# A change to a kernel

A Trainium2 kernel in raw Bass. Each change is traced through the code before it is run; then its result is given, and at the end why.

## The inputs

The reference program's inputs, by name, type and shape:

~~~text
x: float32 [32, 128, 128]
ctx_768: float32 [32, 120, 96]
g_xattn: float32 [2]
g_ffn: float32 [2]
L0_xattn_Wq: float32 [128, 128]
L0_xattn_bq: float32 [128]
L0_xattn_Wk: float32 [96, 128]
L0_xattn_bk: float32 [128]
L0_xattn_Wv: float32 [96, 128]
L0_xattn_bv: float32 [128]
L0_xattn_Wo: float32 [128, 128]
L0_xattn_bo: float32 [128]
L0_ffn_gate_w: float32 [64, 128]
L0_ffn_gate_bias: float32 [64]
L0_ffn_eg_w: float32 [64, 64, 128]
L0_ffn_eu_w: float32 [64, 64, 128]
L0_ffn_ed_w: float32 [64, 128, 64]
L0_ffn_sg_w: float32 [128, 128]
L0_ffn_su_w: float32 [128, 128]
L0_ffn_sd_w: float32 [128, 128]
L1_xattn_Wq: float32 [128, 1024]
L1_xattn_Wk: float32 [96, 1024]
L1_xattn_Wv: float32 [96, 1024]
L1_xattn_Wo: float32 [1024, 128]
L1_xattn_bo: float32 [128]
L1_ffn_g1: float32 [128]
L1_ffn_g2: float32 [128]
L1_ffn_w_down: float32 [128, 64]
L1_ffn_wq: float32 [64, 64]
L1_ffn_wk: float32 [64, 64]
L1_ffn_wv: float32 [64, 64]
L1_ffn_w_up: float32 [64, 128]
L1_ffn_router_w: float32 [128, 8]
L1_ffn_w1: float32 [8, 128, 256]
L1_ffn_w2: float32 [8, 256, 128]
L1_ffn_w3: float32 [8, 128, 256]
~~~

## The kernel

This version passes the check below. Parts that the changes do not touch are left out, as marked.

~~~python
from contextlib import ExitStack, contextmanager
import numpy as np
import concourse.bass as bass
from concourse import mybir
F32 = mybir.dt.float32
F32R = mybir.dt.float32r
F16 = mybir.dt.float16
BF16 = mybir.dt.bfloat16
I32 = mybir.dt.int32
ALU = mybir.AluOpType
ACT = mybir.ActivationFunctionType
AX = mybir.AxisListType
P = 128
NB = 32
NQ = NB // 4
D = 128
# ... lines 17 to 19 left out
HG = 4
NG = H // HG
# ... lines 22 to 25 left out
E0, I0 = 64, 64
E1, I1 = 8, 256
LAT = 64
def wait(eng, sem, count):
    if isinstance(count, int) and count <= 0:
        return
    eng.wait_ge(sem, count)
# ... lines 33 to 40 left out
def keep_low(eng, low, x, high):
    return eng.tensor_tensor(low.bitcast(F32R), x, high, ALU.subtract)
def split_product(pe, out, w, x, start=True, stop=True):
    pe.matmul(out, w[0].bitcast(F32R), x[0].bitcast(F32R), start=start, stop=False)
    pe.matmul(out, w[1].bitcast(F32R), x[0].bitcast(F32R), start=False, stop=False)
    return pe.matmul(out, w[0].bitcast(F32R), x[1].bitcast(F32R), start=False, stop=stop)
def build(nc, x, ctxT, gx, gf, w, consts, out, stop_after=99):
    top = ExitStack()
    with top:
        def sb(name, shape, dt=F32, ctx=top):
            return ctx.enter_context(nc.sbuf_tensor(name, shape, dt))
        in_use = []
        def sem(name):
            in_use.append(nc.alloc_semaphore(name))
            return in_use[-1]
# ... lines 56 to 59 left out
        banks = top.enter_context(nc.psum_tensor("bank", [P, 8, 512], F32))
        bank = [banks[:, i, :] for i in range(8)]
        X = sb("X", [P, NB, D])
        XC = sb("XC", [P, NB, D])
        stat = sb("stat", [P, 4, NB])
        ident = sb("ident", [P, P])
# ... lines 66 to 72 left out
        small = {}
# ... lines 74 to 84 left out
        b_combD = nc.dram_tensor("b_comb", (E0, NB * P), F32, kind="Internal").ap()
        e_combD = nc.dram_tensor("e_comb", (E1, NB * P), F32, kind="Internal").ap()
# ... lines 87 to 100 left out
        def load(eng, dst, src, s):
            eng.dma_start(dst, src).then_inc(s, 16)
            if s is s_load:
                loads.append(1)
# ... lines 105 to 108 left out
            def sync(sp):
                for q in range(4):
                    load(sp, X[:, 8 * q:8 * q + 8, :], x[8 * q:8 * q + 8].rearrange("b t d -> t b d"), s_xload)
                load(sp, ident[:], consts["ident"], s_load)
                load(sp, headsel[:], consts["headsel"], s_load)
                load(sp, maxsel[:], consts["maxsel"], s_load)
                load(sp, rope[:], consts["rope"], s_load)
                load(sp, causal[:], consts["causal"], s_load)
                load(sp, causalT[:], consts["causalT"], s_load)
                load(sp, wkT[:], w["c_wkT"].rearrange("(h p) e -> p h e", p=C_DH), s_load)
                load(sp, wqT[:], w["c_wqT"].rearrange("(h p) d -> p h d", p=C_DH), s_load)
                load(sp, c_wo[:], w["c_wo"].rearrange("(j p) d -> p j d", p=P), s_load)
                for t, name in ((bo1, "c_bo"), (bv0, "a_bv"), (gb0, "a_gbias")):
                    load(sp, t[:], w[name].partition_broadcast(P), s_load)
            @staticmethod
            def scalar(act):
                load(act, gates[:, 0:2], gx.partition_broadcast(P), s_load)
                load(act, gates[:, 2:4], gf.partition_broadcast(P), s_load)
                load(act, bo0[:], w["a_bo"].partition_broadcast(P), s_load)
                for name in small_names:
                    load(act, small[name][:], w[name], s_load)
                act.wait_ge(s_load, all_loads)
                act.activation(tg[:], gates[:], ACT.Tanh).then_inc(s_tg, 1)
                for g in range(NG):
                    act.wait_ge(s_mt, g + 1)
                    act.activation(mT[:, HG * g:HG * g + HG, :], bank[g][0:DC, :].rearrange("p (h d) -> p h d", h=HG),
                                   ACT.Copy, scale=C_DH ** -0.5)
# ... lines 136 to 164 left out
        def stats(tag, bias=None, second=False, src=X, setup=None):
# ... lines 166 to 237 left out
            def __init__(self, tag, ctx, banks, gain=None, lookahead=1):
                self.xn = [sb(f"{tag}_xn{i}", [P, 4, D], ctx=ctx) for i in range(2)]
                self.xs = [sb(f"{tag}_xs{i}", [P, 512], ctx=ctx) for i in range(2)]
                self.banks, self.gain = banks, gain
                self.s_scaled = sem(tag + "_scaled")
                self.s_turned = sem(tag + "_turned")
                self.s_xs = sem(tag + "_xs")
                self.s_used = sem(tag + "_xs_used")
# ... lines 246 to 264 left out
        def quads_ahead(eng, before, body, most=2):
# ... lines 266 to 279 left out
        def attend_both_ways(tag, ctx, Q, K, V, nk, wo, dst, sums=None):
# ... lines 281 to 346 left out
            with nc.Block() as block:
# ... lines 348 to 401 left out
                def _(pe):
# ... lines 403 to 407 left out
                    def score_phase(t, v, groups, bt, vt, turned):
# ... lines 409 to 412 left out
                        for qp, kp in ((0, 0), (0, 1), (1, 0)):
# ... lines 414 to 419 left out
                            if has(bt):
                                for g in turned:
                                    rows = group_rows(g)
# ... lines 423 to 426 left out
                    def shift(u, groups):
                        for g in groups:
                            rows = group_rows(g)
# ... lines 430 to 485 left out
                def _(act):
# ... lines 487 to 496 left out
                    def body(t, v):
# ... lines 498 to 502 left out
                        if has(t - 1):
                            act.wait_ge(s_mt, t)
                            wait(act, s_shB, t - 2)
                            for h in range(HG):
                                i = act.activation(mrow[1 - u][:, h, :].bitcast(F32R), side_b[:, 0:P], ACT.Copy,
                                                   scale=maxsel[:, h:h + 1])
# ... lines 509 to 524 left out
                def _(dve):
# ... lines 526 to 543 left out
                    def body(t, v):
# ... lines 545 to 565 left out
                        if has(t):
# ... lines 567 to 569 left out
                            parts = mz[u][:].rearrange("p (g c) -> p g c", g=NG)
# ... lines 571 to 604 left out
        K = [sb(f"a_K_{part}", [P, NB * P], ctx=att) for part in ("high", "low")]
        V = sb("a_V", [NKV, NB * D], ctx=att)
        own = ExitStack()
# ... lines 608 to 623 left out
        with nc.Block() as block:
# ... lines 625 to 661 left out
            def _(act):
                def body(q, u, ahead):
# ... lines 664 to 670 left out
                    act.activation(qt[u][:], q_b[u][:], ACT.Identity, scale=A_SCALE, bias=small["a_bq"][:, 0:1],
                                   accum_out=sums[:, bass.ds(NQ + q, 1)]).then_inc(s_qcopy, 1)
                quads_ahead(act, lambda: norm.copy(act, 0, 0), body, 1)
            @block.vector
            def _(dve):
# ... lines 676 to 679 left out
                def body(q, u, ahead):
                    dve.wait_ge(s_k, q + 1)
                    wait(dve, s_klow, q - 1)
                    dve.tensor_scalar(kt[u][:, :, 0:NKV], k_b[u][:, 0:4 * NKV].rearrange("p (b k) -> p b k", b=4),
                                      small["a_bk"][:, 0:1], None, ALU.add).then_inc(s_kcopy, 1)
# ... lines 685 to 692 left out
                    keep_high(dve, Q[0][:, bass.ds(q * 512, 512)], qt[u][:]).then_inc(s_qhigh, 1)
                quads_ahead(dve, before, body)
        own.close()
        own = ExitStack()
        attend_both_ways("a_att", own, Q, K, V, NKV, small["a_wo"], X, sums)
        own.close()
# ... lines 699 to 711 stand in the diff
            gu = [sb(f"{tag}_gu{i}", [P, 512], ctx=own) for i in range(2)]
            hid = [sb(f"{tag}_hid{i}", [P, 512], ctx=own) for i in range(2)]
            hid_high = [sb(f"{tag}_hid_high{i}", [P, 512], ctx=own) for i in range(4)]
            hid_low = [sb(f"{tag}_hid_low{i}", [P, 512], ctx=own) for i in range(4)]
            gate_b, up_b, down_b = bank[0:4], bank[4:6], bank[6:8]
            s_w = [sem(f"{tag}_weights{i}") for i in range(2)]
# ... lines 718 to 722 left out
            s_gu = sem(tag + "_gated")
            s_wh = sem(tag + "_weights_high")
            s_wl = sem(tag + "_weights_split")
# ... lines 726 to 744 left out
            def unit(gr, c, k, per=1):
                return gr * (32 // per) + c * (4 // per) + k // per
# ... lines 747 to 763 stand in the diff
                            for r in range(2):
                                rows = combD[bass.ds(gr * 8 + half * 4, 4), c * 512:(c + 1) * 512]
                                sp.dma_start(comb[k][64 * r:64 * r + 64],
                                             rows.rearrange("(u r) t -> r u t", r=2)[r].partition_broadcast(64))\
                                    .then_inc(s_c[k], 16)
                        else:
                            sp.dma_start(comb[k][:], combD[bass.ds(gr * 2 + half, 1), c * 512:(c + 1) * 512]
                                         .partition_broadcast(P)).then_inc(s_c[k], 16)
                    def group(gr, wb, last=False):
                        for c in range(NQ):
# ... lines 774 to 783 stand in the diff
                        with stepped(sp, 2, groups - 2, 2) as gr:
                            group(gr, 0)
                            group(gr + 1, 1)
                    group(groups - 2, 0)
# ... lines 788 to 804 stand in the diff
                        for j in range(8):
                            n = unit(gr, c, j)
                            pool.wait_ge(s_hh, n + 1)
                            wait(pool, s_d, n - 3)
                            keep_low(pool, hid_low[j % 4][:], hid[j % 2][:], hid_high[j % 4][:]).then_inc(s_h, 1)
# ... lines 810 to 813 left out
                def _(pe):
                    def down(gr, c, k, wb):
# ... lines 816 to 821 left out
                        split_product(pe, down_b[(k // 4) % 2][:], [t[:, u * D:(u + 1) * D] for t in wds[wb]],
                                      (hid_high[k % 4][:], hid_low[k % 4][:]), start=(u == 0),
                                      stop=(u == 3)).then_inc(s_d, 1)
                    def pair(gr, c, wb, before, prepare=False):
                        for j in range(8):
                            n = unit(gr, c, j)
# ... lines 828 to 834 stand in the diff
                            wait(pe, s_gu, n - 1)
                            split_product(pe, up_b[j % 2][:], [t[:, u * P:(u + 1) * P] for t in wus[wb]],
                                          x_parts).then_inc(s_u, 1)
                            if j >= 3:
                                down(gr, c, j - 3, wb)
# ... lines 840 to 845 left out
                def _(act):
                    def high_hidden(n, k):
                        act.wait_ge(s_p, n + 1)
                        wait(act, s_d, n - 3)
                        act.activation(hid_high[k % 4][:].bitcast(F32R), hid[k % 2][:], ACT.Copy).then_inc(s_hh, 1)
                    def pair(gr, c, wb, before, prepare=False):
                        for j in range(8):
                            n = unit(gr, c, j)
                            act.wait_ge(s_g, n + 1)
                            act.activation(gate_b[j % 4][:], gate_b[j % 4][:], ACT.Silu).then_inc(s_silu, 1)
# ... lines 856 to 860 left out
                def _(dve):
                    def add(gr, c, k):
# ... lines 863 to 868 left out
                        dve.tensor_tensor(y, down_b[(k // 4) % 2][:], y, ALU.add).then_inc(s_y, 1)
                    def pair(gr, c, wb, before, prepare=False):
                        for j in range(8):
                            n = unit(gr, c, j)
                            dve.wait_ge(s_u, n + 1)
                            if j % 2 == 0:
                                dve.wait_ge(s_c[j // 2], (gr * 8 + c + 2) * 8 * per)
                            wait(dve, s_p, n - 1)
                            dve.tensor_tensor(gu[j % 2][:], up_b[j % 2][:], comb[j // 2][:, (j % 2) // share, :],
                                              ALU.mult).then_inc(s_gu, 1)
                            dve.wait_ge(s_gu, n + 1)
                            dve.wait_ge(s_silu, n + 1)
                            wait(dve, s_h, n - 1)
                            dve.tensor_tensor(hid[j % 2][:], gate_b[j % 4][:], gu[j % 2][:], ALU.mult).then_inc(s_p, 1)
                            if prepare and j % 2 == 1 and j < 6:
# ... lines 884 to 891 stand in the diff
                    add(groups - 1, NQ - 2, 7)
            own.close()
        def add_experts(tag, YT, gate, store):
# ... lines 895 to 900 left out
            with nc.Block() as block:
                @block.scalar
                def _(act):
                    def body(q, u):
                        wait(act, s_t, q - 1)
                        act.activation(ys[u][:], YT[:, bass.ds(q * 512, 512)], ACT.Copy,
                                       scale=gate).then_inc(s_ys, 1)
# ... lines 908 to 918 left out
                def _(dve):
                    def body(q, u):
                        dve.wait_ge(s_t, q + 1)
                        d = X[:, bass.ds(q * 4, 4), :].rearrange("p b d -> p (b d)")
                        dve.tensor_tensor(d, bank[u][:], d, ALU.add).then_inc(s_x, 1)
                    over_quads(dve, body)
                if store:
                    @block.sync
                    def _(sp):
                        def body(q, u):
                            sp.wait_ge(s_x, q + 1)
                            sp.dma_start(out[bass.ds(q * 4, 4)].rearrange("b t d -> t b d"),
                                         X[:, bass.ds(q * 4, 4), :]).then_inc(s_st, 16)
# ... lines 932 to 935 left out
        def pad_top(pool, t, first, total, last_sem):
# ... lines 937 to 955 stand in the diff
            s_root = sem(tag + "_root_set")
            s_rs = sem(tag + "_rstd")
            s_shift = sem(tag + "_shift_ready")
            s_scaled = sem(tag + "_scaled")
# ... lines 960 to 963 left out
            s_logit = sem(tag + "_logits")
            s_cb = sem(tag + "_comb_ready")
            s_ct = sem(tag + "_comb_turned")
            s_cc = sem(tag + "_comb_copied")
            turn_b = bank[0:2]
            logits = [bank[2 + i][:, 0:4 * ne] for i in range(2)]
# ... lines 970 to 988 stand in the diff
                        for b in range(4 * q, 4 * q + 4):
                            i = dve.bn_stats(bn[:, b, :], src[:, b, :])
                        i.then_inc(s_bn, 1)
                    def gather_stats(q):
                        dve.wait_ge(s_bn, q + 1)
                        for b in range(4 * q, 4 * q + 4):
                            i = dve.bn_aggr(mv[:, b, :], bn[:, b, :])
                        i.then_inc(s_mv, 1)
                    def variance(q):
# ... lines 998 to 1004 stand in the diff
                            dve.tensor_tensor(shift[:, part], mv[:, part, 0], mv[:, part, 0], ALU.mult).then_inc(s_shift, 1)
                    def mean_square(q):
                        part = slice(4 * q, 4 * q + 4)
                        if not centred:
# ... lines 1009 to 1015 stand in the diff
                            gather_stats(t - 1)
                        if 0 <= t - 2 < NQ:
# ... lines 1018 to 1023 stand in the diff
                    pool.memset(root[:], -0.5).then_inc(s_root, 1)
                    pool_setup(pool)
                    pool.wait_ge(s_root, 1)
                    def roots(q):
# ... lines 1028 to 1036 stand in the diff
                        chunk = slice(q * 512, q * 512 + 512)
# ... lines 1038 to 1066 stand in the diff
                        act.wait_ge(s_turned, q + 1)
                        act.activation(XT[0][:, q * 512:q * 512 + 512].bitcast(F32R), turn_b[u][:], ACT.Copy,
                                       **kw).then_inc(s_xhigh, 1)
                        wait(act, s_xt, q - 1)
# ... lines 1071 to 1080 stand in the diff
                        if 0 <= t - 1 < NQ:
# ... lines 1082 to 1092 stand in the diff
                        u = q % 2
# ... lines 1094 to 1100 stand in the diff
                        pe.wait_ge(s_xs, q + 1)
                        wait(pe, s_scored, q - 1)
                        for j in range(4):
                            i = pe.matmul(logits[u][:, j * ne:(j + 1) * ne], xs[u][:, j * P:(j + 1) * P], gateT[:],
                                          start=True, stop=True)
                        i.then_inc(s_logit, 1)
                    def turn_comb(q):
                        u = q % 2
                        pe.wait_ge(s_cb, q + 1)
                        pe.wait_ge(s_xs, NQ)
                        wait(pe, s_cc, q - 1)
                        for k in range(turns):
                            i = pe.transpose(turned_comb[u][:, k * P:(k + 1) * P],
                                             comb[q][:].rearrange("p j e -> p (j e)")[:, k * P:(k + 1) * P], ident[:])
                        i.then_inc(s_ct, 1)
                    for t in range(NQ + 1):
                        if t < NQ:
# ... lines 1118 to 1130 stand in the diff
                self.eng, self.s, self.n = eng, s, start
            def carried(self, i):
# ... lines 1133 to 1136 left out
                self.n = self.n + 1
                self.eng.wait_ge(self.s, self.n)
# ... lines 1139 to 1145 stand in the diff
        gs = sb("b_gs", [P, 4, G0 + 4], ctx=own)
        gr_ = sb("b_gr", [P, 4, G0 + 4], ctx=own)
        g8 = sb("b_g8", [P, 4, 8], ctx=own)
        ms = sb("b_ms", [P, 4, E0 + 2], ctx=own)
        mr = sb("b_mr", [P, 4, E0 + 2], ctx=own)
        m8 = sb("b_m8", [P, 4, 8], ctx=own)
        cw = [sb(f"b_cw{i}", [P, 4, E0], ctx=own) for i in range(NQ)]
        ssum = sb("b_ssum", [P, NQ, 4], ctx=own)
        s_sig = sem("b_sigmoid")
# ... lines 1155 to 1158 left out
        def b_scores(logits, s_logit, s_cb):
            def dve_scores(dve):
                chain = Chain(dve, s_bv, 0)
                dve.wait_ge(s_pad, 2)
                for q in range(NQ):
# ... lines 1164 to 1182 left out
                    chain(dve.scalar_tensor_tensor(cw[q][:], mr[:, :, 0:E0], -BIG, ms[:, :, 0:E0], ALU.is_equal, ALU.mult))
                    chain(dve.tensor_reduce(ssum[:, q, :], cw[q][:], AX.X, ALU.add))
                    chain(dve.tensor_scalar(ssum[:, q, :], ssum[:, q, :], 1e-8, None, ALU.add))
                    dve.reciprocal(ssum[:, q, :], ssum[:, q, :]).then_inc(s_rc, 1)
            def act_scores(act, q):
# ... lines 1188 to 1205 stand in the diff
        sh_low = [sb(f"sh_hid_low{i}", [P, 512], ctx=own) for i in range(2)]
        sh_w = [[sb(f"sh_w{i}_{part}", [P, P], ctx=own) for part in ("high", "low")] for i in range(3)]
        s_swh = sem("sh_weights_high")
        s_swl = sem("sh_weights_split")
        s_gu = sem("sh_gate_up")
        s_sil = sem("sh_gate_up_stored")
        s_shp = sem("sh_product")
        s_shh = sem("sh_hidden_high")
        s_shl = sem("sh_hidden_split")
        s_sd = sem("sh_down")
# ... lines 1216 to 1222 stand in the diff
                    for k in range(3):
                        keep_high(pool, sh_w[k][0][:], cls.weights[k][:]).then_inc(s_swh, 1)
                        pool.wait_ge(s_swh, k + 1)
                        keep_low(pool, sh_w[k][1][:], cls.weights[k][:], sh_w[k][0][:]).then_inc(s_swl, 1)
                if 0 <= t < NQ:
                    u = t % 2
                    pool.wait_ge(s_sil, t + 1)
                    pool.tensor_tensor(sh_up[u][:], sh_up[u][:], sh_gate[u][:], ALU.mult).then_inc(s_shp, 1)
                if 0 <= t - 1 < NQ:
                    u = (t - 1) % 2
                    pool.wait_ge(s_shh, t)
                    keep_low(pool, sh_low[u][:], sh_up[u][:], sh_high[u][:]).then_inc(s_shl, 1)
            @classmethod
# ... lines 1236 to 1248 stand in the diff
                    return
# ... lines 1250 to 1275 stand in the diff
        if stop_after == 2:
            return dump()
        stats("c_stat", bias=bo1)
        att = ExitStack()
        XT = [sb(f"c_XT_{part}", [P, NB * P], ctx=att) for part in ("high", "low")]
        own = ExitStack()
        norm = Norm("cn", own, bank[0:2])
        s_xhigh = sem("cn_high")
        with nc.Block() as block:
# ... lines 1285 to 1288 left out
            def _(act):
                def body(q, u):
                    act.wait_ge(norm.s_turned, q + 1)
                    act.activation(XT[0][:, bass.ds(q * 512, 512)].bitcast(F32R), bank[u][:], ACT.Copy).then_inc(s_xhigh, 1)
                over_quads(act, body)
            @block.vector
            def _(dve):
                def low(q, u):
                    dve.wait_ge(s_xhigh, q + 1)
                    chunk = bass.ds(q * 512, 512)
                    keep_low(dve, XT[1][:, chunk], bank[u][:], XT[0][:, chunk]).then_inc(norm.s_xs, 1)
# ... lines 1300 to 1309 left out
        own = ExitStack()
        def parts(name, shape, count=None):
            if count is None:
                return [sb(f"{name}_{part}", shape, ctx=own) for part in ("high", "low")]
# ... lines 1314 to 1322 left out
        shift = sb("c_shift", [P, 8, HG], ctx=own)
# ... lines 1324 to 1326 left out
        key_b, side_b, score_b, turn_b, out_b = bank[0], bank[1], bank[2:4], bank[4:6], bank[6:8]
        s_cs = [sem(f"c_ctx_loaded{i}") for i in range(2)]
        s_wh = sem("c_weights_high")
        s_wl = sem("c_weights_split")
# ... lines 1331 to 1337 left out
        s_shift = sem("c_shift_ready")
# ... lines 1339 to 1358 left out
        with nc.Block() as block:
# ... lines 1360 to 1471 left out
            def _(act):
                act.wait_ge(s_vzero, 1)
                def slot(bb, j):
# ... lines 1475 to 1488 left out
                    if here(bb, j - 1):
# ... lines 1490 to 1494 left out
                        for h in range(HG):
                            i = act.activation(prob[k][:, h, :], score_b[g % 2][:, h * NKV:(h + 1) * NKV], ACT.Exp,
                                               bias=shift[:, k, h:h + 1], accum_out=sums[:, k, h:h + 1])
# ... lines 1498 to 1556 left out
        own = ExitStack()
# ... lines 1558 to 1561 left out
        part = [sb(f"d_part{i}", [P, 4, 512], ctx=own) for i in range(2)]
        s_wh = sem("d_wrot_high_ready")
        s_wl = sem("d_wrot_split")
# ... lines 1565 to 1571 left out
        with nc.Block() as block:
# ... lines 1573 to 1587 left out
            def _(pe):
                def down(q, u):
# ... lines 1590 to 1636 left out
            def _(dve):
                def low_latents(q, u):
                    dve.wait_ge(s_lh, q + 1)
                    keep_low(dve, lat[u][LAT:P], bank[2][LAT:P, :], lat[u][LAT:P]).then_inc(s_lat, 1)
                def before():
                    keep_high(dve, wrot_high[:].rearrange("p k d -> p (k d)"), small["d_rot"][:]).then_inc(s_wh, 1)
# ... lines 1643 to 1645 left out
                def body(q, u, ahead):
                    wait(dve, s_sum, 2 * q - 2)
                    for k in range(4):
# ... lines 1649 to 1651 left out
                        dve.tensor_tensor(part[u][:, k, :].rearrange("p (b t) -> p b t", b=4),
                                          bank[4 + k][:].rearrange("p (b t) -> p b t", b=4),
                                          rope[:, k, :].unsqueeze(1).broadcast_to([P, 4, P]), ALU.mult).then_inc(s_part, 1)
# ... lines 1655 to 1658 left out
        own = ExitStack()
        attend_both_ways("dt", own, QT, KT, V, P, small["d_up8"], Z)
        own.close()
        att.close()
# ... lines 1663 to 1669 stand in the diff
        mx = sb("e_max", [P, NQ, 4], ctx=own)
        pr = sb("e_probs", [P, 4, E1 + 6], ctx=own)
        pm = sb("e_matched", [P, 4, E1 + 6], ctx=own)
        p8 = sb("e_p8", [P, 4, 8], ctx=own)
        ew = [sb(f"e_w{i}", [P, 4, 32], ctx=own) for i in range(NQ)]
        es = sb("e_sum", [P, 2 * NQ, 4], ctx=own)
        s_lg = sem("e_shifted")
# ... lines 1677 to 1680 left out
        s_res = sem("e_residual")
        E_STEPS = 8
        def e_scores(logits, s_logit, s_cb):
            def dve_scores(dve):
                chain = Chain(dve, s_ev, 0)
                def shifted(q):
                    dve.wait_ge(s_logit, q + 1)
                    l = logits[q % 2].rearrange("p (j e) -> p j e", j=4)
                    dve.tensor_reduce(mx[:, q, :], l, AX.X, ALU.max).then_inc(s_mx, 1)
                    dve.wait_ge(s_mx, q + 1)
                    wait(dve, s_ex, q - 1)
                    dve.tensor_tensor(lg[q % 2][:], l, mx[:, q, :].unsqueeze(2).broadcast_to([P, 4, E1]),
                                      ALU.subtract).then_inc(s_lg, 1)
                dve.wait_ge(s_epad, 1)
                shifted(0)
                for q in range(NQ):
# ... lines 1697 to 1712 left out
                    dve.tensor_tensor(w, w, es[:, NQ + q, :].unsqueeze(2).broadcast_to([P, 4, E1]), ALU.mult).then_inc(s_cb, 1)
            def act_scores(act, q):
                act.wait_ge(s_lg, q + 1)
                wait(act, s_ev, (q - 2) * E_STEPS + 3)
# ... lines 1717 to 1736 stand in the diff
    head = (np.arange(P) % 32) // 8
    headsel = (head[:, None] == np.arange(HG)[None, :]).astype(np.float32)
# ... lines 1739 to 1780 left out
def kernel(stop_after=99, **inputs):
# ... lines 1782 to 1792 left out
    m, weights, consts = declare(main), declare(w), declare(constants())
# ... lines 1794 to 1797 left out
~~~

## The check

Each version is built for the chip and then run in the instruction-level simulator with its race detector on. The run must end, and the outputs must be finite and agree with the reference within bounds. A version can fail by a data race, a semaphore race, a deadlock, NaN or inf, wrong values, a read of memory that it has not written, or a refusal by the build. The simulator fills memory that was never written with NaN and refuses most reads of bytes that still belong to an earlier tile.

## Change 1, to the kernel above

~~~diff
--- before.py
+++ after.py
@@ -699,13 +699,35 @@
         att.close()
         if stop_after == 1:
             return dump()
-        def experts(tag, XT, combD, s_stored, wg, wu, wd, units, share, start_from_zero, YT):
+        class ExpertWeights:
+            def __init__(self, ctx, tag, gate, up, down):
+                self.sources = gate, up, down
+                self.whole = [sb(f"{tag}_w_{k}", [P, 512], ctx=ctx) for k in ("gate", "up", "down")]
+                self.parts = [[[sb(f"{tag}_{k}_{part}{i}", [P, 512], ctx=ctx) for part in ("high", "low")] for i in range(2)]
+                              for k in ("wg", "wu", "wd")]
+                self.s_first = sem(tag + "_first_weights")
+                self.s_high = sem(tag + "_first_weights_high")
+            def load(self, sp, gr, s):
+                for k in range(2):
+                    sp.dma_start(self.whole[k][:], self.sources[k][:, bass.ds(gr * 512, 512)]).then_inc(s, 16)
+                sp.dma_start(self.whole[2][:].rearrange("p (u d) -> p u d", u=4),
+                             self.sources[2][bass.ds(gr * 512, 512)].rearrange("(u p) d -> p u d", p=P)).then_inc(s, 16)
+            def sync(self, sp):
+                self.load(sp, 0, self.s_first)
+            def scalar(self, act):
+                act.wait_ge(self.s_first, 48)
+                for k in range(3):
+                    i = act.activation(self.parts[k][0][0][:].bitcast(F32R), self.whole[k][:], ACT.Copy)
+                i.then_inc(self.s_high, 1)
+            def gpsimd(self, pool):
+                pool.wait_ge(self.s_high, 1)
+                for k in range(3):
+                    keep_low(pool, self.parts[k][0][1][:], self.whole[k][:], self.parts[k][0][0][:])
+        def experts(tag, XT, combD, s_stored, weights, units, share, start_from_zero, YT):
             own = ExitStack()
             groups = units // 4
-            whole = [sb(f"{tag}_w_{k}", [P, 512], ctx=own) for k in ("gate", "up", "down")]
-            wgs = [[sb(f"{tag}_wg_{part}{i}", [P, 512], ctx=own) for part in ("high", "low")] for i in range(2)]
-            wus = [[sb(f"{tag}_wu_{part}{i}", [P, 512], ctx=own) for part in ("high", "low")] for i in range(2)]
-            wds = [[sb(f"{tag}_wd_{part}{i}", [P, 512], ctx=own) for part in ("high", "low")] for i in range(2)]
+            whole = weights.whole
+            wgs, wus, wds = weights.parts
             per = 2 // share
             comb = [XC[:, 8 * i:8 * i + 4 * per, :].rearrange("p b d -> p (b d)")
                     .rearrange("p (e t) -> p e t", t=512) for i in range(4)]
@@ -747,17 +769,13 @@
             with nc.Block() as block:
                 @block.sync
                 def _(sp):
-                    def weights(gr, wb):
+                    def load_weights(gr, wb):
                         wait(sp, s_d, gr * 32 - 32)
-                        if isinstance(gr, int) and gr == 1:
-                            sp.wait_ge(s_wl, 3)
-                        for dst, src in ((whole[0], wg), (whole[1], wu)):
-                            sp.dma_start(dst[:], src[:, bass.ds(gr * 512, 512)]).then_inc(s_w[wb], 16)
-                        sp.dma_start(whole[2][:].rearrange("p (u d) -> p u d", u=4),
-                                     wd[bass.ds(gr * 512, 512)].rearrange("(u p) d -> p u d", p=P))\
-                            .then_inc(s_w[wb], 16)
+                        weights.load(sp, gr, s_w[wb])
                     def spread(gr, c, half):
                         n = gr * 32 + c * 4 + half * 2
+                        if isinstance(gr, int) and gr == 0:
+                            sp.wait_ge(s_stored[c], 64)
                         wait(sp, s_p, n - 6)
                         k = (c % 2) * 2 + half
                         if share == 1:
@@ -774,10 +792,7 @@
                             for half in range(2):
                                 spread(gr, c, half)
                             if c == 1 and not last:
-                                weights(gr + 1, 1 - wb)
-                    weights(0, 0)
-                    for k in range(2):
-                        sp.wait_ge(s_stored[k], 32 * NQ)
+                                load_weights(gr + 1, 1 - wb)
                     group(0, 0)
                     group(1, 1, last=groups == 2)
                     if groups > 4:
@@ -788,17 +803,15 @@
                     group(groups - 1, 1, last=True)
                 def high_weights(dve, gr, wb, k):
                     if k == 0:
-                        dve.wait_ge(s_w[wb], (gr - wb) * 24 + 48)
+                        dve.wait_ge(s_w[wb], (gr - wb) * 24 + 48 * wb)
                         wait(dve, s_d, gr * 32 - 32)
                     keep_high(dve, (wgs, wus, wds)[k][wb][0][:], whole[k][:]).then_inc(s_wh, 1)
                 def low_weights(pool, gr, wb, k):
                     t = (wgs, wus, wds)[k][wb]
-                    pool.wait_ge(s_wh, gr * 3 + k + 1)
+                    pool.wait_ge(s_wh, gr * 3 + k - 2)
                     keep_low(pool, t[1][:], whole[k][:], t[0][:]).then_inc(s_wl, 1)
                 @block.gpsimd
                 def _(pool):
-                    for k in range(3):
-                        low_weights(pool, 0, 0, k)
                     if start_from_zero:
                         pool.memset(YT[:], 0.0).then_inc(s_zero, 1)
                     def pair(gr, c, wb, before, prepare=False):
@@ -828,7 +841,7 @@
                             u = j % 4
                             x_parts = [t[:, bass.ds((c + j // 4) * 512, 512)] for t in XT]
                             if j == 0 and isinstance(c, int) and c == 0:
-                                pe.wait_ge(s_wl, gr * 3 + 3)
+                                wait(pe, s_wl, gr * 3)
                             wait(pe, s_p, n - 3)
                             split_product(pe, gate_b[j % 4][:], [t[:, u * P:(u + 1) * P] for t in wgs[wb]],
                                           x_parts).then_inc(s_g, 1)
@@ -884,8 +897,6 @@
                                 high_weights(dve, gr + 1, 1 - wb, j // 2)
                             if (j - 4) % 4 == 3 and (j >= 4 or before is not None):
                                 add(gr, c, j - 4)
-                    for k in range(3):
-                        high_weights(dve, 0, 0, k)
                     if start_from_zero:
                         dve.wait_ge(s_zero, 1)
                     walk(dve, pair)
@@ -937,19 +948,22 @@
             for k in range(first, total):
                 i = pool.memset(t[:, :, k:k + 1], BIG * (k - first + 1))
             i.then_inc(last_sem, 1)
-        def settle(tag, ctx, src, centred, gain, XT, combD, s_stored, gateT, ne, comb, scores, shared=None):
+        def settle(tag, ctx, src, dst, gain, XT, combD, s_stored, gateT, ne, comb, scores, weights, shared=None):
+            centred = dst is not None
             bn = sb(f"{tag}_bn", [P, NB, 6], ctx=ctx)
             mv = sb(f"{tag}_mv", [P, NB, 2], ctx=ctx)
             var = sb(f"{tag}_var", [P, NB], ctx=ctx)
             rstd = sb(f"{tag}_rstd", [P, NB], ctx=ctx)
             shift = sb(f"{tag}_shift", [P, NB], ctx=ctx)
-            negmean = sb(f"{tag}_negmean", [P, NB], ctx=ctx)
             root = sb(f"{tag}_root", [P, 4], ctx=ctx)
-            xn = [sb(f"{tag}_xn{i}", [P, 4, D], ctx=ctx) for i in range(2)]
+            if centred:
+                xn = [dst[:, 4 * i:4 * i + 4, :] for i in range(NQ)]
+            else:
+                xn = [sb(f"{tag}_xn{i}", [P, 4, D], ctx=ctx)[:] for i in range(2)] * (NQ // 2)
             xs = [sb(f"{tag}_xs{i}", [P, 512], ctx=ctx) for i in range(2)]
             width = comb[0].shape[2]
             turns = 4 * width // P
-            stage = [sb(f"{tag}_stage{i}", [P, turns * P], ctx=ctx) for i in range(2)]
+            stage = [sb(f"{tag}_stage{i}", [P, turns * P], ctx=ctx) for i in range(NQ)]
             s_bn = sem(tag + "_tile_stats")
             s_mv = sem(tag + "_mean_and_variance")
             s_var = sem(tag + "_variance_ready")
@@ -970,19 +984,18 @@
             turned_comb = [bank[i][:, 0:turns * P] for i in range(2)]
             kw = {} if gain is None else {"scale": gain[:, 0:1]}
             with nc.Block() as block:
-                dve_scores, act_scores, pool_scores, pool_setup, s_scored = scores(logits, s_logit, s_cb)
+                dve_scores, act_scores, pool_scores, pool_last, pool_setup, s_scored = scores(logits, s_logit, s_cb)
                 @block.sync
                 def _(sp):
+                    weights.sync(sp)
                     for q in range(NQ):
                         sp.wait_ge(s_cc, q + 1)
                         for j in range(4):
                             per = P // width
                             rows = (j % per) * width
                             sp.dma_start(combD[:, q * 512 + j * P:q * 512 + (j + 1) * P],
-                                         stage[q % 2][rows:rows + ne, (j // per) * P:(j // per + 1) * P])\
-                                .then_inc(s_stored[q % 2], 16)
-                    for k in range(2):
-                        sp.wait_ge(s_stored[k], 32 * NQ)
+                                         stage[q][rows:rows + ne, (j // per) * P:(j // per + 1) * P])\
+                                .then_inc(s_stored[q], 16)
                 @block.vector
                 def _(dve):
                     def tile_stats(q):
@@ -998,7 +1011,6 @@
                         part = slice(4 * q, 4 * q + 4)
                         if centred:
                             dve.wait_ge(s_mv, q + 1)
-                            dve.tensor_scalar(negmean[:, part], mv[:, part, 0], -1.0, None, ALU.mult)
                             dve.tensor_scalar(var[:, part], mv[:, part, 1], EPS, None, ALU.add).then_inc(s_var, 1)
                         else:
                             dve.wait_ge(s_mv, q + 1)
@@ -1009,7 +1021,15 @@
                             dve.wait_ge(s_shift, q + 1)
                             dve.scalar_tensor_tensor(var[:, part], shift[:, part], EPS, mv[:, part, 1], ALU.add,
                                                      ALU.add).then_inc(s_var, 1)
-                    for t in range(NQ + 3):
+                    def centre(q):
+                        if centred:
+                            dve.wait_ge(s_rs, q + 1)
+                            for j in range(4):
+                                b = 4 * q + j
+                                i = dve.tensor_scalar(xn[q][:, j, :], src[:, b, :], mv[:, b, 0:1], rstd[:, b:b + 1],
+                                                      ALU.subtract, ALU.mult)
+                            i.then_inc(s_scaled, 1)
+                    for t in range(NQ + 4):
                         if t < NQ:
                             tile_stats(t)
                         if 0 <= t - 1 < NQ:
@@ -1018,6 +1038,8 @@
                             variance(t - 2)
                         if 0 <= t - 3 < NQ:
                             mean_square(t - 3)
+                        if 0 <= t - 4 < NQ:
+                            centre(t - 4)
                     dve_scores(dve)
                 @block.gpsimd
                 def _(pool):
@@ -1028,9 +1050,6 @@
                         part = slice(4 * q, 4 * q + 4)
                         pool.wait_ge(s_var, q + 1)
                         pool.tensor_tensor(rstd[:, part], var[:, part], root[:], ALU.pow).then_inc(s_rs, 1)
-                        if centred:
-                            pool.wait_ge(s_rs, q + 1)
-                            pool.tensor_tensor(shift[:, part], negmean[:, part], rstd[:, part], ALU.mult).then_inc(s_shift, 1)
                     def low_tokens(q):
                         pool.wait_ge(s_xhigh, q + 1)
                         pool.wait_ge(s_xs, q + 1)
@@ -1038,29 +1057,27 @@
                         keep_low(pool, XT[1][:, chunk], xs[q % 2][:], XT[0][:, chunk]).then_inc(s_xt, 1)
                     roots(0)
                     roots(1)
-                    for t in range(NQ + 7):
+                    for t in range(NQ + 6):
                         if t + 2 < NQ:
                             roots(t + 2)
                         if t < NQ:
                             low_tokens(t)
-                        pool_scores(pool, t - 1)
+                        if t == 6:
+                            weights.gpsimd(pool)
+                        pool_scores(pool, t)
                         if shared is not None:
-                            shared.gpsimd(pool, t - 6)
+                            shared.gpsimd(pool, t - 5)
+                        pool_last(pool, t - 5)
                 @block.scalar
                 def _(act):
                     def scale(q):
-                        u = q % 2
+                        if centred:
+                            return
                         act.wait_ge(s_rs, q + 1)
-                        if centred:
-                            act.wait_ge(s_shift, q + 1)
                         wait(act, s_turned, q - 1)
                         for j in range(4):
                             b = 4 * q + j
-                            if centred:
-                                i = act.activation(xn[u][:, j, :], src[:, b, :], ACT.Identity, scale=rstd[:, b:b + 1],
-                                                   bias=shift[:, b:b + 1])
-                            else:
-                                i = act.activation(xn[u][:, j, :], src[:, b, :], ACT.Copy, scale=rstd[:, b:b + 1])
+                            i = act.activation(xn[q][:, j, :], src[:, b, :], ACT.Copy, scale=rstd[:, b:b + 1])
                         i.then_inc(s_scaled, 1)
                     def store_tokens(q):
                         u = q % 2
@@ -1071,10 +1088,8 @@
                         wait(act, s_logit, q - 1)
                         act.activation(xs[u][:], turn_b[u][:], ACT.Copy, **kw).then_inc(s_xs, 1)
                     def stage_comb(q):
-                        u = q % 2
                         act.wait_ge(s_ct, q + 1)
-                        wait(act, s_stored[u], (q - u) * 32)
-                        act.activation(stage[u][:], turned_comb[u], ACT.Copy).then_inc(s_cc, 1)
+                        act.activation(stage[q][:], turned_comb[q % 2], ACT.Copy).then_inc(s_cc, 1)
                     for t in range(NQ + 2):
                         if t < NQ:
                             scale(t)
@@ -1082,11 +1097,14 @@
                             store_tokens(t - 1)
                         if 0 <= t - 2 < NQ:
                             act_scores(act, t - 2)
-                    for q in range(NQ + 2):
+                    weights.scalar(act)
+                    for q in range(NQ + 3):
+                        if shared is not None:
+                            shared.scalar(act, q)
                         if q < NQ:
                             stage_comb(q)
                         if shared is not None:
-                            shared.scalar(act, q)
+                            shared.scalar_behind(act, q)
                 @block.tensor
                 def _(pe):
                     def turn(q):
@@ -1094,7 +1112,7 @@
                         pe.wait_ge(s_scaled, q + 1)
                         wait(pe, s_xs, q - 1)
                         for j in range(4):
-                            i = pe.transpose(turn_b[u][:, j * P:(j + 1) * P], xn[u][:, j, :], ident[:])
+                            i = pe.transpose(turn_b[u][:, j * P:(j + 1) * P], xn[q][:, j, :], ident[:])
                         i.then_inc(s_turned, 1)
                     def logits_of(q):
                         u = q % 2
@@ -1118,13 +1136,15 @@
                             turn(t)
                         if 0 <= t - 1 < NQ:
                             logits_of(t - 1)
-                    for q in range(NQ + 1):
+                    if shared is not None:
+                        pe.wait_ge(s_scored, NQ)
+                    for q in range(NQ + 2):
                         if shared is not None:
                             shared.tensor_first(pe, q, s_xt)
                         if q < NQ:
                             turn_comb(q)
                         if shared is not None:
-                            shared.tensor_second(pe, q - 1)
+                            shared.tensor_second(pe, q - 2)
         token = sb("token", [P, 1])
         class Chain:
             def __init__(self, eng, s, start):
@@ -1139,7 +1159,8 @@
         moe = ExitStack()
         XT = [sb(f"b_XT_{part}", [P, NB * P], ctx=moe) for part in ("high", "low")]
         YT = sb("b_YT", [P, NB * P], ctx=moe)
-        s_stored = [sem(f"b_comb_stored{i}") for i in range(2)]
+        s_stored = [sem(f"b_comb_stored{i}") for i in range(NQ)]
+        weights = ExpertWeights(moe, "b_moe", w["b_wgT"], w["b_wuT"], w["b_wdT"])
         own = ExitStack()
         G0 = 8
         sc = [sb(f"b_sc{i}", [P, 4, E0], ctx=own) for i in range(NQ)]
@@ -1188,18 +1209,19 @@
                 act.wait_ge(s_logit, q + 1)
                 act.activation(sc[q][:].rearrange("p j e -> p (j e)"), logits[q % 2], ACT.Sigmoid).then_inc(s_sig, 1)
             def pool_scores(pool, q):
-                if 0 <= q < NQ:
+                if 1 <= q <= NQ:
+                    q = q - 1
                     pool.wait_ge(s_sig, q + 1)
                     pool.tensor_tensor(sc[q][:], sc[q][:], gb0[:].unsqueeze(1).broadcast_to([P, 4, E0]), ALU.add).then_inc(s_sc, 1)
-                if 0 <= q - 2 < NQ:
-                    k = q - 2
+            def pool_last(pool, k):
+                if 0 <= k < NQ:
                     pool.wait_ge(s_rc, k + 1)
                     pool.tensor_tensor(cw[k][:], cw[k][:], ssum[:, k, :].unsqueeze(2).broadcast_to([P, 4, E0]),
                                        ALU.mult).then_inc(s_cb, 1)
             def pool_setup(pool):
                 pad_top(pool, gs, G0, G0 + 4, s_pad)
                 pad_top(pool, ms, E0, E0 + 2, s_pad)
-            return dve_scores, act_scores, pool_scores, pool_setup, s_sig
+            return dve_scores, act_scores, pool_scores, pool_last, pool_setup, s_sig
         sh_gate = [sb(f"sh_gate{i}", [P, 512], ctx=own) for i in range(2)]
         sh_up = [sb(f"sh_up{i}", [P, 512], ctx=own) for i in range(2)]
         sh_high = [sb(f"sh_hid_high{i}", [P, 512], ctx=own) for i in range(2)]
@@ -1216,7 +1238,7 @@
         s_sy = sem("sh_copied")
         class Shared:
             weights = [small[name] for name in ("sgT", "suT", "sdT")]
-            gate_b, up_b, down_b = bank[4], bank[5], bank[6:8]
+            gate_b, up_b, down_b = (bank[4], bank[2]), (bank[5], bank[3]), bank[6:8]
             @classmethod
             def gpsimd(cls, pool, t):
                 if t == -1:
@@ -1236,13 +1258,14 @@
             def tensor_first(cls, pe, q, s_xt):
                 if not 0 <= q < NQ:
                     return
+                u = q % 2
                 if q == 0:
                     pe.wait_ge(s_swl, 3)
                 pe.wait_ge(s_xt, q + 1)
-                wait(pe, s_sil, q)
+                wait(pe, s_sil, q - 1)
                 x_parts = [t[:, q * 512:q * 512 + 512] for t in XT]
-                split_product(pe, cls.gate_b[:], [t[:] for t in sh_w[0]], x_parts)
-                split_product(pe, cls.up_b[:], [t[:] for t in sh_w[1]], x_parts).then_inc(s_gu, 1)
+                split_product(pe, cls.gate_b[u], [t[:] for t in sh_w[0]], x_parts)
+                split_product(pe, cls.up_b[u], [t[:] for t in sh_w[1]], x_parts).then_inc(s_gu, 1)
             @classmethod
             def tensor_second(cls, pe, q):
                 if not 0 <= q < NQ:
@@ -1250,26 +1273,29 @@
                 u = q % 2
                 pe.wait_ge(s_shl, q + 1)
                 wait(pe, s_sy, q - 1)
-                split_product(pe, cls.down_b[u][:], [t[:] for t in sh_w[2]], (sh_high[u][:], sh_low[u][:])).then_inc(s_sd, 1)
+                split_product(pe, cls.down_b[u], [t[:] for t in sh_w[2]], (sh_high[u][:], sh_low[u][:])).then_inc(s_sd, 1)
             @classmethod
             def scalar(cls, act, t):
                 if t < NQ:
                     u = t % 2
                     act.wait_ge(s_gu, t + 1)
-                    wait(act, s_sd, t - 1)
-                    act.activation(sh_gate[u][:], cls.gate_b[:], ACT.Silu)
-                    act.activation(sh_up[u][:], cls.up_b[:], ACT.Copy).then_inc(s_sil, 1)
+                    wait(act, s_shl, t - 1)
+                    act.activation(sh_gate[u][:], cls.gate_b[u], ACT.Silu)
+                    act.activation(sh_up[u][:], cls.up_b[u], ACT.Copy).then_inc(s_sil, 1)
                 if 0 <= t - 1 < NQ:
                     u = (t - 1) % 2
                     act.wait_ge(s_shp, t)
+                    wait(act, s_sd, t - 2)
                     act.activation(sh_high[u][:].bitcast(F32R), sh_up[u][:], ACT.Copy).then_inc(s_shh, 1)
-                if 0 <= t - 2 < NQ:
-                    u = (t - 2) % 2
-                    act.wait_ge(s_sd, t - 1)
-                    act.activation(YT[:, (t - 2) * 512:(t - 1) * 512], cls.down_b[u][:], ACT.Copy).then_inc(s_sy, 1)
-        settle("b_route", own, X, True, None, XT, b_combD, s_stored, small["a_gate"], E0, cw, b_scores, Shared)
+            @classmethod
+            def scalar_behind(cls, act, t):
+                if 0 <= t - 3 < NQ:
+                    u = (t - 3) % 2
+                    act.wait_ge(s_sd, t - 2)
+                    act.activation(YT[:, (t - 3) * 512:(t - 2) * 512], cls.down_b[u], ACT.Copy).then_inc(s_sy, 1)
+        settle("b_route", own, X, XC, None, XT, b_combD, s_stored, small["a_gate"], E0, cw, b_scores, weights, Shared)
         own.close()
-        experts("b_moe", XT, b_combD, s_stored, w["b_wgT"], w["b_wuT"], w["b_wdT"], E0 * I0 // P, 1, False, YT)
+        experts("b_moe", XT, b_combD, s_stored, weights, E0 * I0 // P, 1, False, YT)
         add_experts("b_add", YT, tg[:, 2:3], False)
         moe.close()
         renew_semaphores()
@@ -1663,7 +1689,8 @@
         moe = ExitStack()
         XT = [sb(f"e_XT_{part}", [P, NB * P], ctx=moe) for part in ("high", "low")]
         YT = sb("e_YT", [P, NB * P], ctx=moe)
-        s_stored = [sem(f"e_comb_stored{i}") for i in range(2)]
+        s_stored = [sem(f"e_comb_stored{i}") for i in range(NQ)]
+        weights = ExpertWeights(moe, "e_moe", w["e_wg"], w["e_wu"], w["e_wd"])
         own = ExitStack()
         ex = [sb(f"e_exp{i}", [P, 4, E1], ctx=own) for i in range(2)]
         lg = [sb(f"e_logit{i}", [P, 4, E1], ctx=own) for i in range(2)]
@@ -1717,20 +1744,22 @@
                 act.activation(ex[q % 2][:], lg[q % 2][:], ACT.Exp).then_inc(s_ex, 1)
                 act.activation(Z[:, 4 * q:4 * q + 4, :], Z[:, 4 * q:4 * q + 4, :], ACT.Copy, scale=tg[:, 3:4]).then_inc(s_res, 1)
             def pool_scores(pool, q):
-                if 0 <= q < NQ:
-                    part = slice(4 * q, 4 * q + 4)
-                    pool.wait_ge(s_res, q + 1)
+                if 1 <= q <= NQ:
+                    part = slice(4 * q - 4, 4 * q)
+                    pool.wait_ge(s_res, q)
                     pool.tensor_tensor(X[:, part, :].rearrange("p b d -> p (b d)"),
                                        X[:, part, :].rearrange("p b d -> p (b d)"), Z[:, part, :].rearrange("p b d -> p (b d)"),
                                        ALU.add)
+            def pool_last(pool, k):
+                pass
             def pool_setup(pool):
                 for q in range(NQ):
                     pool.memset(ew[q][:], 0.0)
                 pad_top(pool, pr, E1, E1 + 6, s_epad)
-            return dve_scores, act_scores, pool_scores, pool_setup, s_lg
-        settle("e_route", own, XC, False, small["g2"], XT, e_combD, s_stored, small["d_router"], E1, ew, e_scores)
+            return dve_scores, act_scores, pool_scores, pool_last, pool_setup, s_lg
+        settle("e_route", own, XC, None, small["g2"], XT, e_combD, s_stored, small["d_router"], E1, ew, e_scores, weights)
         own.close()
-        experts("e_moe", XT, e_combD, s_stored, w["e_wg"], w["e_wu"], w["e_wd"], E1 * I1 // P, I1 // P, True, YT)
+        experts("e_moe", XT, e_combD, s_stored, weights, E1 * I1 // P, I1 // P, True, YT)
         add_experts("e_add", YT, tg[:, 3:4], True)
         moe.close()
 def constants():
~~~

### Trace

1. Hunks in order.
- `ExpertWeights`: `whole` and `parts` move to the `moe` scope; group 0 is loaded (`s_first`), copied high on ACT (`s_high`) and low on Pool inside `settle`.
- `experts` sync: `load_weights` loses the `s_wl >= 3` wait at gr 1; `spread` waits `s_stored[c] >= 64` at gr 0.
- `high_weights`, `low_weights` and the PE wait get new counts on `s_w`, `s_wh`, `s_wl`; the group-0 prologues go.
- `settle`: centred `xn` are slices of `XC`; `stage` and `s_stored` become NQ = 8 each; the final `s_stored` waits go; `centre` runs on DVE; `negmean` and Pool's `shift` go.
- Pool, ACT and PE loops are re-timed; `pool_last` and `scalar_behind` are split off.
- `Shared`: gate banks 4/2, up banks 5/3; new waits on `s_sil`, `s_shl`, `s_sd`.
- `e_scores`: index shift and an empty `pool_last`.

2. Weight counts. Group 0 no longer raises `s_w[0]`, `s_wh`, `s_wl`.
- `s_w`: gr 1 (wb 1) needs 0 + 48 = 48, first load on `s_w[1]`. Gr 2 (wb 0) needs 48, first load on `s_w[0]`. Gr 3 needs 48 + 48 = 96, second load. Gr 7 needs 144 + 48 = 192, fourth load on `s_w[1]`. All agree.
- `s_wh`: gr 1, k 0..2 needs 1, 2, 3; gr 7, k 2 needs 21 = 7 × 3 increments.
- PE: `s_wl >= gr * 3`: 0, 3, up to 21, matching seven groups of three.

3. Can the gr 1 load overwrite `whole` while group 0 is being split? The dropped `s_wl >= 3` wait covered this; `s_d >= 0` is void. The readers of `whole` now sit in the `settle` block, so the order rests on the end of that `nc.Block()`. The same boundary orders Pool's unsignalled `keep_low` into `parts[k][0][1]` before PE's first read. The kernel hands `XT` and `YT` across that boundary without a semaphore and frees `own` there, which needs engine work finished at block end. Inside the block, `s_first >= 48` counts all three DMAs, and `s_high` sits on the last of three in-order ACT copies.

4. DMA stores to `combD`. Each q issues four DMAs on `s_stored[q]`, total 64, and `spread` at gr 0 waits for 64 on chunk c before reading columns c·512. Gr 0 is the integer call `group(0, 0)`, covering c = 0..7. The wait is the full count on a private semaphore, so it is unambiguous.

The stores read `stage[q]`, allocated with `ctx=own`, and the waits `sp.wait_ge(s_stored[k], 32 * NQ)` at the end of `settle` are removed. `own.close()` follows, and `experts` allocates `gu`, `hid`, `hid_high`, `hid_low` (12 × 2 KiB) from the same starting address. Can a write of those land on `stage[q]` bytes while a store still reads them?
- Offsets in b: `sc` 8 KiB, small top-k tiles about 2.7 KiB, `cw` 8 KiB, shared tiles 16 + 3 KiB. That passes 24 KiB before `stage` begins, so there is no overlap with the printed tiles.
- Offsets in e, per partition: `ex` 256 B, `lg` 256, `mx` 128, `pr` 224, `pm` 224, `p8` 128, `ew` 4096, `es` 256, total 5568. Then `bn` 768, `mv` 256, `var`/`rstd`/`shift` 384, `root` 16 (about 7000), `xn` 4096, `xs` 4096, reaching about 15200. With width 32, `turns` = 1 and `stage` is 8 × 512 B, about 15200 to 19300.
- Expert tiles: `gu` 0–4096, `hid` 4096–8192, `hid_high[0..3]` 8192–16384, `hid_low[0]` 16384–18432, `hid_low[1]` 18432–20480.
- So `stage[0..2]` lies under `hid_high[3]`, `stage[2..6]` under `hid_low[0]`, and `stage[6..7]` under `hid_low[1]`.

5. Ordering of those writes. Pool writes `hid_low[0]` at unit n = 0, after `s_hh >= 1`, `s_p >= 1`, and DVE's wait on `s_c[0]`. The DVE constant `(gr * 8 + c + 2) * 8 * per` at gr 0, c 0 gives 16·per: one spread, that of chunk 0, half 0. That spread follows only `s_stored[0] >= 64`. `hid_low[1]` at n = 1 depends on the same `s_c[0]`. Nothing on this chain waits for `s_stored[3..7]`; SP meets those waits only at c = 3..7, behind `s_p >= n - 6` (6 at c = 3), which comes later. The Trainium skill page "DMA: Bandwidth & Descriptors" states that completion is not FIFO per issuing engine and that only the full semaphore count says the data landed. The stores were issued in the earlier block, so the open question is whether block end also waits for outstanding DMAs; the Trainium skill does not say. The removed lines were the only printed order between those DMA reads and the reuse of the bytes, so in the printed code the pair is unordered.

6. `XC` as `xn` in b. DVE `centre(q)` waits `s_rs >= q + 1`, which follows `s_mv`, so `mv` is complete; both pointer scalars are fp32. Eight distinct slices need no reuse wait. PE reads after `s_scaled`. `comb` later overwrites `XC` by DMA in the next block, after the transposes. Whether `XC` holds live data here lies in omitted lines; `comb` already overwrites it right afterwards.

7. Banks 2 and 3 shared with `logits`. `pe.wait_ge(s_scored, NQ)` with `s_scored = s_sig` places all eight sigmoid reads before the first write of bank 2 or 3. `s_sil >= q - 1` frees the banks of q − 2. `sh_gate`/`sh_up[u]` rewrite at t waits `s_shl >= t - 1`, the low pass of t − 2, which follows its product and high copy. `sh_high` for t − 1 waits `s_sd >= t - 2`, the down of t − 3, same slot. `sh_low` for t − 1 follows `s_shh >= t`, which carries that wait.

8. Deadlock. Pool at t = 6 waits `s_high`, which ACT raises after its first loop. That loop needs `s_xt >= 6` for `store_tokens(7)`, supplied at Pool t = 5, and `s_logit >= 8`, which needs ACT, PE and, through `s_scaled`, DVE's `centre(7)` behind Pool's `roots(7)` at t = 5. Before that, Pool t = 5 runs `pool_last(0)`, waiting `s_rc >= 1`: DVE needs `centre(7)` (`roots(7)` at t = 5 precedes it) and `s_sc >= 1` from t = 1. `shared.gpsimd(0)` at t = 5, however, comes before `pool_last` and waits `s_sil >= 1`, from ACT's second loop. ACT gets there with `s_xt >= 6` already given at t = 5 start; PE's `tensor_first(0)` needs `s_swl >= 3` (t = 4), `s_sig >= 8`, `s_xt >= 1`. All are available, so no cycle forms. Later trips: ACT q needs `s_ct >= q + 1`, from `s_cb` at Pool t = q + 5, which needs `s_sil >= q + 1`, raised earlier in the same ACT trip. PE `tensor_second(q - 2)` needs `s_shl >= q - 1` (Pool t = q + 4) and `s_sy >= q - 3` (ACT trip q − 1). Last trips: Pool t = 13 gives `s_shl` 8, ACT q = 10 copies chunk 7. In e, ACT's `s_ev` wait at q needs DVE's round q − 2, which needs ACT's Exp of q − 2, issued earlier.

9. Space. The weights (30 KiB) now coexist with `settle`; b adds 6 KiB of `stage` and drops 4 KiB of `xn`. Printed b tiles: 32 + 48 + 30 + about 52 = 162 KiB plus omitted constants; the total cannot be formed. Semaphore use grows by eight per phase.

10. Weighing. Counts, banks and waits close. The open fault is step 5: in the e phase Pool's first `hid_low` writes share bytes with `stage[3..7]`, whose store DMAs are no longer awaited before the memory is reused. It depends on allocation offsets and on block end not draining DMAs. Space refusal ranks second and cannot be shown. The forecast is a data race.

Verdict before the run: it fails with a data race (chance of passing: 42 in 100).

### Result

The version passed the check. It also gave the right result on a Trainium2 chip.

## Why change 1 passed

A near version failed with a semaphore race:

~~~text
SemaphoreRace: SP (I-3805) waits for semaphore $161 b_comb_stored0 >= 64, which can be met by SP (I-2808) (incremented it to 16), SP (I-2809) (incremented it to 32), SP (I-2810) (incremented it to 48), SP (I-2811) (incremented it to 64) and also by SP (I-2838) (incremented it to 208), SP (I-2839) (incremented it to 224), SP (I-2840) (incremented it to 240), SP (I-2841) (incremented it to 256): on hardware the wait may pass after either.
~~~

From that version to this one:

~~~diff
--- before.py
+++ after.py
@@ -776,5 +776,5 @@
                         n = gr * 32 + c * 4 + half * 2
                         if isinstance(gr, int) and gr == 0:
-                            sp.wait_ge(s_stored[c % 2], (c // 2 + 1) * 64)
+                            sp.wait_ge(s_stored[c], 64)
                         wait(sp, s_p, n - 6)
                         k = (c % 2) * 2 + half
@@ -996,5 +996,5 @@
                             sp.dma_start(combD[:, q * 512 + j * P:q * 512 + (j + 1) * P],
                                          stage[q][rows:rows + ne, (j // per) * P:(j // per + 1) * P])\
-                                .then_inc(s_stored[q % 2], 16)
+                                .then_inc(s_stored[q], 16)
                 @block.vector
                 def _(dve):
@@ -1160,5 +1160,5 @@
         XT = [sb(f"b_XT_{part}", [P, NB * P], ctx=moe) for part in ("high", "low")]
         YT = sb("b_YT", [P, NB * P], ctx=moe)
-        s_stored = [sem(f"b_comb_stored{i}") for i in range(2)]
+        s_stored = [sem(f"b_comb_stored{i}") for i in range(NQ)]
         weights = ExpertWeights(moe, "b_moe", w["b_wgT"], w["b_wuT"], w["b_wdT"])
         own = ExitStack()
@@ -1690,5 +1690,5 @@
         XT = [sb(f"e_XT_{part}", [P, NB * P], ctx=moe) for part in ("high", "low")]
         YT = sb("e_YT", [P, NB * P], ctx=moe)
-        s_stored = [sem(f"e_comb_stored{i}") for i in range(2)]
+        s_stored = [sem(f"e_comb_stored{i}") for i in range(NQ)]
         weights = ExpertWeights(moe, "e_moe", w["e_wg"], w["e_wu"], w["e_wd"])
         own = ExitStack()
~~~

The change holds at the handover of `combD`. `settle` no longer ends with `sp.wait_ge(s_stored[k], 32 * NQ)`, so the stores may still be in flight when `experts` starts. Each q now owns `s_stored[q]`, raised by four DMAs of 16. `sp.wait_ge(s_stored[c], 64)` is therefore the full count and only chunk c can meet it.

The Trainium skill page "DMA: Bandwidth & Descriptors" gives the rule: one semaphore per in-flight slot, since later DMAs can fill a shared count.

The near version used `s_stored[q % 2]`. `b_comb_stored0` then took 16 DMAs (q = 0, 2, 4, 6) up to 256, and the wait for chunk 0 asked for 64. The message names I-2808 to I-2811 and also I-2838 to I-2841, likely q = 0 and q = 6. Message and page agree. The original kernel also shared two semaphores, protected by waits for the whole 256 and by `wait(act, s_stored[u], (q - u) * 32)`.

The reuse of `stage` bytes is likely closed by `dve.wait_ge(s_c[j // 2], ...)`. The same page says that within one queue of one DMA engine, a later descriptor's completion implies earlier ones finished reading. The 128-partition `comb` load in e follows every store on SP and likely spans all 16 engines. No run isolates this.

The trace in hindsight. Step 5 went wrong at "in the printed code the pair is unordered". The byte sums of step 4 recount correctly (5568, then `stage` at about 15200 to 19300), though the shared starting address was assumed. Step 5 applied the rule on data having landed to a hazard that needs only the source reads finished, and missed the page's read guarantee per queue.

The code shows every `stage` store issued on SP before the first `comb` load, and `gu`, `hid`, `hid_high` and `hid_low` all first written behind the `s_c[0]` wait. Block end was the wrong question: the near version's message suggests it does not drain SP's DMAs.

"behind `s_p >= n - 6` (6 at c = 3)" is off. `s_stored[3]` is awaited before that wait, behind `s_p >= 4`. Step 4 closed the semaphore risk correctly. The space refusal ranked second did not occur.

To carry over. When a final wait on store DMAs becomes per-chunk waits, check that each semaphore's awaited value counts all of that chunk's DMAs, and that every increment it does not count is ordered after the wait or after the increments it counts. For reuse of the stores' SBUF source, check whether the first writer waits on a later DMA from the same queue that covers the same engines.
